# A change to a kernel

A Trainium2 kernel in raw Bass. Each change is traced through the code before it is run; then its result is given, and at the end why.

## The inputs

From the reference program:

~~~python
kernel_name = 'mk_adj_resnorm_d4_adj_256_762a5c'
~~~

The reference program's inputs, by name, type and shape:

~~~text
x: float32 [2708, 256]
adj: float32 [2708, 2708]
L0_gnn_gat_W: float32 [3, 256, 256]
L0_gnn_gat_a: float32 [3, 512, 1]
L0_gnn_edge_Wih: float32 [768, 256]
L0_gnn_edge_Whh: float32 [768, 256]
L0_gnn_edge_bih: float32 [768]
L0_gnn_edge_bhh: float32 [768]
L0_gnn_node_Wih: float32 [768, 256]
L0_gnn_node_Whh: float32 [768, 256]
L0_gnn_node_bih: float32 [768]
L0_gnn_node_bhh: float32 [768]
L1_gnn_W: float32 [256, 256]
L1_gnn_b: float32 [256]
L2_gnn_W: float32 [2, 256, 128]
L2_gnn_a: float32 [2, 256, 1]
L3_gnn_W: float32 [256, 256]
L3_gnn_a_src: float32 [4, 64]
L3_gnn_a_dst: float32 [4, 64]
L3_gnn_bias: float32 [256]
~~~

## The kernel

This version passes the check below. Parts that the changes do not touch are left out, as marked.

~~~python
from contextlib import ExitStack, contextmanager
import numpy as np
import concourse.bass as bass
from concourse import mybir
F32 = mybir.dt.float32
BF16 = mybir.dt.bfloat16
I32 = mybir.dt.int32
U8 = mybir.dt.uint8
ALU = mybir.AluOpType
ACT = mybir.ActivationFunctionType
AX_X = mybir.AxisListType.X
RMAX = bass.bass_isa.ReduceOp.max
P = 128
N = 2708
D = 256
KD = D // P
R = P
R2 = 124
T = -(-N // R)
TAIL = N - (T - 1) * R
RPC = 4
W = RPC * R
CW2 = RPC * R2
CH = -(-T // RPC)
WL = N - (CH - 1) * W
QUADS = T // 4
LOADS = (QUADS + 1) // 2
H0, H2, H3 = 3, 2, 4
C2, C3 = D // H2, D // H3
DQ = P // H3
# ... lines 31 to 36 stand in the diff
NEG = -1e30
EPS = 1e-5
SLOPE = 0.2
class Chain:
    def __init__(self, eng, sem):
        self.eng, self.sem, self.count = eng, sem, 0
    def __call__(self, ins):
        ins.then_inc(self.sem, 1)
        self.count += 1
        self.eng.wait_ge(self.sem, self.count)
    @contextmanager
    def either(self):
        before = self.count
# ... lines 50 to 52 left out
UNITS = CH * T
UNITS3 = CW * T
def kp(t):
    return R if t < T - 1 else TAIL
# ... lines 57 to 60 left out
def blocks2(c):
    rows = min(CW2, N - c * CW2)
# ... lines 63 to 83 left out
def build(nc, x, adj, gat_W, gat_a, e_Wih, e_Whh, e_bih, e_bhh, n_Wih, n_Whh, n_bih, n_bhh,
          W1, b1, W2, a2, W3, a_src, a_dst, b3, out):
    V, S, G, PE = nc.vector, nc.scalar, nc.gpsimd, nc.tensor
    e_rows = nc.dram_tensor("e_rows", (H0, T * R), F32).ap()
    d_rows = nc.dram_tensor("d_rows", (H0, T * R), F32).ap()
    m_rows = nc.dram_tensor("m_rows", (CH, H0 * W), F32).ap()
    r2_rows = nc.dram_tensor("r2_rows", (H2, T * R), F32).ap()
    r3_rows = nc.dram_tensor("r3_rows", (H3, T * R), F32).ap()
    adj_T = nc.dram_tensor("adj_T", (N, N), F32).ap()
# ... lines 93 to 99 stand in the diff
        def sb(*shape, dt=F32):
            n = int(np.prod(shape))
            words = n if dt == F32 else (n + 1) // 2 if dt == BF16 else (n + 3) // 4
            a = arena[:, top[0]:top[0] + words]
            top[0] += words + words % 2
            assert top[0] <= ARENA, top[0]
            if dt != F32:
                a = a.bitcast(dt)[:, 0:n]
            if len(shape) > 1:
                names = "abcd"[:len(shape)]
                a = a.rearrange(f"p ({' '.join(names)}) -> p {' '.join(names)}", **dict(zip(names, shape)))
            return a
        def sem(name):
            return ctx.enter_context(nc.semaphore(name))
        ident = sb(P)
        noteye = sb(P)
        ones = sb(P)
        zrow = sb(BANK, dt=BF16)
        xnat = sb(T, D)
        dn = sb(T)
        rowsum = sb(T)
        mv = sb(T, 2)
# ... lines 122 to 128 stand in the diff
        b1_bc = sb(D)
        b3_bc = sb(D)
        xs = sb(2, D)
        xT = sb(2, KD, P)
# ... lines 133 to 139 stand in the diff
        has_neg = sb(1)
        has_neg_int = has_neg.bitcast(I32)
        stage_base = top[0]
        supT = sb(KD, N)
        esT_at = top[0]
        esT = sb(KD, N)
        e6 = sb(2 * H0, T)
        e_step = sb(H0, T)
        e_neg = sb(H0, T)
        e_tail = sb(3)
        hs_tail = sb(D)
        d_s = sb(P)
        negm = sb(H0, T)
# ... lines 153 to 168 stand in the diff
        a3_bc = sb(2, H3, C3)
        prod = sb(D * H0)
# ... lines 171 to 185 stand in the diff
        g_wn = sb(4, 6, D)
        g_brz = sb(2, 2 * D)
        g_bnh = sb(2, 2 * D)
        sT = sb(2, KD, P)
# ... lines 190 to 198 left out
        top[0] = stage_base
# ... lines 200 to 204 left out
        top[0] = after_mask
# ... lines 206 to 213 left out
        top[0] = stage_base
        proj3 = sb(T, D + 2 * H3)
        g3 = sb(T, H3, DQ)
        rawT3 = sb(RAW3, N)
        after_raw3 = top[0]
        r3_bc = sb(H3, N)
# ... lines 220 to 222 left out
        top[0] = after_raw3
        tmp3 = sb(T, D)
        u3 = sb(T, D)
# ... lines 226 to 232 stand in the diff
        w1T_ok = sem("w1T_ok")
        projs = [[sem(f"l{l}_{s}") for s in ("xt_ps", "xt_ok", "proj_ps", "proj_ok", "sums")] for l in (0, 2, 3)]
        rows = {k: [None] + [sem(f"{k}_{s}") for s in ("ps", "sb", "dram", "bc")[0:3 if k == "d" else 4]] for k in ("e", "d", "r2", "r3")}
        steps = dict(A="transposed diag_ok at_ok mask_ok e21_free summed", C="relu_ok clamp_ok y_ok p_ok")
        rest_bc = {k: sem(f"{k}_rest_bc") for k in ("r2", "r3")}
        sw = {k: dict(blk_in=[sem(f"{k}_blk_in{i}") for i in range(2 if k == "A" else 4)],
                      **{s: sem(f"{k}_{s}") for s in (names + " mm_done acc_free").split()})
# ... lines 240 to 243 left out
        l1_mask, l1_mm, l1_raw, l1_h1, l1_added = (sem(f"l1_{s}") for s in ("mask", "mm", "raw", "h1", "added"))
        l2_scaled, l2_p, l2_mm, l2_read, l2_heads = (sem(f"l2_{s}") for s in ("scaled", "p", "mm", "read", "heads"))
        l3_in = [sem(f"l3_in{i}") for i in range(3)]
# ... lines 247 to 253 stand in the diff
        mbc_in = sem("mbc_in")
        g_in, g_wps, g_wok = sem("g_in"), sem("g_wps"), sem("g_wok")
        g_tps, g_tok, g_ready, g_pre, g_thok, g_tok2, g_nok = (
# ... lines 257 to 264 left out
        elu_in, elu_ok = sem("elu_in"), sem("elu_ok")
        sum_ps, sum_ok = sem("sum_ps"), sem("sum_ok")
        stored = sem("stored")
# ... lines 268 to 277 stand in the diff
            load(eng, dst[0:R, 0:T - 1, :], src[0:(T - 1) * R, :].rearrange("(t p) d -> p t d", p=R), s)
            load(eng, dst[0:TAIL, T - 1, :], src[(T - 1) * R:N, :], s)
        def tl(a, t, nr):
            return a[0:nr, t, :]
        def head_of(n, h):
            c, t = divmod(n, T)
            if t < T - 1:
                return (E[0:R, n % 3, h, 0:wid(c)], m_bc[0:R, c % 2, h, 0:wid(c)], e_neg[0:R, h, t:t + 1], e6[0:R, h, t:t + 1])
            part = slice(h * GAP, (h + 1) * GAP)
            return E[part, n % 3, 0, 0:wid(c)], m_bc[part, c % 2, h, 0:wid(c)], e_tail[part, 1:2], e_tail[part, 0:1]
# ... lines 288 to 294 left out
        def wide_load(sp, i):
            ld = WideLoad(i)
            if i >= 2:
                sp.wait_ge(sw["A"]["transposed"], WideLoad(i - 2).units_after)
                sp.wait_ge(sw["A"]["summed"], i - 1)
            cols = slice(ld.tiles[0] * R, ld.tiles[0] * R + ld.width)
            if ld.c < CH - 1:
                load(sp, ablk[0:R, ld.buf, :, 0:ld.width], adj[ld.c * W:(ld.c + 1) * W, cols].rearrange(
                    "(r p) n -> p r n", p=R), sw["A"]["wide_in"][ld.buf])
            else:
                for r, nr in enumerate(rows_in(ld.c)):
                    load(sp, ablk[0:nr, ld.buf, r, 0:ld.width], adj[ld.c * W + r * R:ld.c * W + r * R + nr, cols],
                         sw["A"]["wide_in"][ld.buf])
        def row_load(sp, i):
            if i:
                sp.wait_ge(b_rowfree, i)
            load(sp, arow[0:kp(i), :], adj[i * R:i * R + kp(i), :], b_in)
# ... lines 312 to 326 left out
        def tail_loads(sp):
            sp.wait_ge(tail_zero, 1)
            col = lambda rows, h: rows[h:h + 1, (T - 1) * R:(T - 1) * R + TAIL].rearrange("a n -> n a")
            for h in range(H0):
                part = slice(h * GAP, h * GAP + TAIL)
                load(sp, hs_tail[part, :], hw_rows[(T - 1) * R:N, h * D:(h + 1) * D], tail_in)
                sp.dma_start(e_tail[part, 0:1], col(e_rows, h), allow_slow_non_contiguous=True).then_inc(tail_in, 16)
                sp.dma_start(e_tail[part, 2:3], col(d_rows, h), allow_slow_non_contiguous=True).then_inc(tail_in, 16)
# ... lines 335 to 355 left out
        def sp_rows(sp, k, dram, heads, bc):
            sp.wait_ge(rows[k][2], 1)
            load(sp, dram.rearrange("h (t p) -> (h t) p", p=R), (d_s if k == "d" else rows_s)[0:heads * T, 0:R], rows[k][3])
            sp.wait_ge(rows[k][3], 16)
            if k in ("r2", "r3"):
                load(sp, bc[:, :, 0:W], dram[:, 0:W].partition_broadcast(P), rows[k][4])
                load(sp, bc[:, :, W:N], dram[:, W:N].partition_broadcast(P), rest_bc[k])
            elif bc is not None:
                for h in range(heads):
                    load(sp, bc[:, h, :], dram[h:h + 1, 0:N].partition_broadcast(P).rearrange("p a n -> p (a n)"),
                         rows[k][4])
# ... lines 367 to 410 stand in the diff
                c, t = divmod(n, T)
                unit_loads(sp, n)
                if c + 1 < CH:
                    i, h = side_slot(c, t)
                    if h == 0 and t:
                        row_load(sp, i)
                    if t == 17 and c + 2 < CH:
                        row_load(sp, (c + 2) * RPC)
# ... lines 419 to 432 left out
            for c in range(CH):
                sp.wait_ge(l2_heads, H2 * sum(len(blocks2(i)) for i in range(c + 1)))
# ... lines 435 to 456 left out
            sp.dma_start(out[0:(T - 1) * R, :].rearrange("(t p) d -> p t d", p=R), xnat[0:R, 0:T - 1, :]).then_inc(stored, 16)
            sp.dma_start(out[(T - 1) * R:N, :], xnat[0:TAIL, T - 1, :]).then_inc(stored, 16)
            sp.wait_ge(stored, 32)
        def pool_diag(pool):
            s = sw["A"]
            for t in range(T):
# ... lines 463 to 467 left out
                b = ablk[0:nr, ld.buf, u, u * R:u * R + nr]
                G.tensor_tensor(b, b, noteye[0:nr, 0:nr], ALU.mult).then_inc(s["diag_ok"], 1)
        @block.gpsimd
        def _(pool):
# ... lines 472 to 474 left out
            G.memset(ident, 0.0)
            link(G.memset(noteye, 1.0))
            G.affine_select(out=ident, in_=ident, compare_op=ALU.not_equal, fill=1.0, base=0, pattern=[[-1, P]],
# ... lines 478 to 489 stand in the diff
            stage_end(pool, "pool")
            for i in range(T):
                pool.wait_ge(b_in, 16 * (i + 1))
                b = arow[0:kp(i), i * R:i * R + kp(i)]
                G.tensor_tensor(b, b, noteye[0:kp(i), 0:kp(i)], ALU.mult).then_inc(b_diag, 1)
# ... lines 495 to 522 left out
        def pe_project(pe, i, wcat, cols):
            xt_ps, xt_ok, proj_ps, proj_ok, _ = projs[i]
            def turn(t):
                if t >= 2:
                    pe.wait_ge(xt_ok, t - 1)
                for kk in range(KD):
                    ins = PE.transpose(psT[t % 2][:, kk * P:kk * P + kp(t)], xnat[0:kp(t), t, kk * P:(kk + 1) * P],
                                       ident[0:kp(t), 0:kp(t)])
                ins.then_inc(xt_ps, 1)
            def product(t):
                pe.wait_ge(xt_ok, t + 1)
                if t >= 2:
                    pe.wait_ge(proj_ok, t - 1)
                for kk in range(KD):
                    for b, (lo, hi) in enumerate(splits(cols)):
                        ins = PE.matmul(bank(2 * (t % 2) + b)[0:kp(t), 0:hi - lo], xT[:, t % 2, kk, 0:kp(t)], wcat[:, kk, lo:hi],
                                        start=kk == 0, stop=kk == KD - 1)
                ins.then_inc(proj_ps, 1)
            def node_sum(t):
                pe.wait_ge(proj_ok, t + 1)
                rhs = proj2[0:kp(t), t, :, 0:C2] if i == 1 else proj3[0:kp(t), t, 0:D]
                return PE.matmul(bank(4)[:, 0:D], ones[0:kp(t), :], rhs, start=t == 0, stop=t == T - 1)
            turn(0)
            for t in range(T):
                if t + 1 < T:
                    turn(t + 1)
                product(t)
                if i and t >= 2:
                    node_sum(t - 2)
            if i:
                node_sum(T - 2)
                node_sum(T - 1).then_inc(sum_ps, 1)
        def splits(cols):
            return [(0, cols)] if cols <= 512 else [(0, 512), (512, cols)]
        def pe_rows(k, src, heads, b=5):
            PE.transpose(bank(b)[0:heads * T, 0:P], src, ident[:, :]).then_inc(rows[k][1], 1)
        def opened(b):
            PE.matmul(bank(b), zrow[:, 0:P], zrow, start=True, stop=True)
# ... lines 561 to 575 stand in the diff
                ld = WideLoad(c * LOADS * 2 + t // 4)
                if n >= 2:
                    pe.wait_ge(s["at_ok"], n - 1)
# ... lines 579 to 582 left out
                for r, nr in enumerate(rows_in(c)):
                    ins = PE.transpose(psT[n % 2][0:kp(t), r * R:r * R + nr],
                                       ablk[0:nr, ld.buf, r, (t % 4) * R:(t % 4) * R + kp(t)], ident[0:nr, 0:nr])
                ins.then_inc(s["transposed"], 1)
            def products_A(n):
                c, t = divmod(n, T)
                k, w, be = kp(t), wid(c), 4 + c % 2
                pe.wait_ge(s["at_ok"], n + 1)
                if t == 0 and c >= 2:
                    pe.wait_ge(s["acc_free"], c - 1)
# ... lines 593 to 600 left out
                for m, lo, wide_u in ((Mp, 0, 2 * H0), (Mm, H0, 2 * H0 + 1)):
                    for r, nr in enumerate(rows_in(c)):
                        ins = PE.matmul(bank(be)[0:nr, r * 21:(r + 1) * 21].rearrange("p (s h) -> p s h", s=3)[:, :, 0:wide_u],
                                        m[0:k, n % 2, r * R:r * R + nr], ub[0:k, t, :, lo:lo + wide_u],
                                        start=False, stop=t == T - 1, skip_group_check=True)
                ins.then_inc(s["mm_done"], 1)
            transposes_A(0)
            for n in range(UNITS):
# ... lines 609 to 617 stand in the diff
                pe.wait_ge(nst_ok, c + 1)
                PE.transpose(bank(6)[0:H0 * nt, 0:P], nst[:, 0:H0 * nt], ident).then_inc(nst_ps, 1)
            maxima_turned(0)
            for n in range(UNITS):
                c, t = divmod(n, T)
                if t == 0 and c >= 2:
                    pe.wait_ge(s["acc_free"], c - 1)
# ... lines 625 to 627 left out
                elif c == 0:
                    pe.wait_ge(tail_in, 16 * 3 * H0)
# ... lines 630 to 694 left out
            def product_h1(t):
                pe.wait_ge(l1_raw, t // RPC + 1)
# ... lines 697 to 715 left out
            for n in range(UNITS):
# ... lines 717 to 722 left out
                for h in range(H2):
                    pe.wait_ge(l2_p, n * H2 + h + 1)
# ... lines 725 to 771 left out
        def act_project(act, i):
            xt_ps, xt_ok, proj_ps, proj_ok, _ = projs[i]
            for t in range(T):
                act.wait_ge(xt_ps, t + 1)
                if t >= 2:
                    act.wait_ge(proj_ps, t - 1)
                S.copy(xT[:, t % 2, :, 0:kp(t)], psT[t % 2][:, 0:D].rearrange("p (k n) -> p k n", k=KD)[:, :, 0:kp(t)]
                       ).then_inc(xt_ok, 1)
            if i:
                act.wait_ge(sum_ps, i)
                S.copy(sum_bc, bank(4)[:, 0:D]).then_inc(sum_ok, 1)
        def act_rows(act, k, heads):
            act.wait_ge(rows[k][1], 1)
            dst, b = (d_s, 4) if k == "d" else (rows_s, 5)
            S.copy(dst[0:heads * T, :], bank(b)[0:heads * T, 0:P]).then_inc(rows[k][2], 1)
        def act_std(act, i):
            act.wait_ge(ln_var, i + 1)
            S.activation(rstd, rstd, ACT.Sqrt).then_inc(ln_std, 1)
        def act_copy_sweep(act):
            s = sw["A"]
            def supports(c):
                act.wait_ge(s["mm_done"], (c + 1) * T)
                S.copy(supT[:, :, c * W:c * W + wid(c)], bank(2 * (c % 2), 2).rearrange("p (f n) -> p f n", f=KD)[:, :, 0:wid(c)]
                       ).then_inc(s["acc_free"], 1)
            for n in range(UNITS):
# ... lines 797 to 801 left out
                S.copy(AT[0:kp(t), n % 4, 0:wid(c)], psT[n % 2][0:kp(t), 0:wid(c)]).then_inc(s["at_ok"], 1)
                if c and t == 1:
                    supports(c - 1)
                act.wait_ge(s["at_ok"], n + 1)
                act.dma_start(adj_T[t * R:t * R + kp(t), c * W:c * W + wid(c)], AT[0:kp(t), n % 4, 0:wid(c)]
                              ).then_inc(at_out[n % 4], 16)
            supports(CH - 1)
            for i in range(4):
# ... lines 810 to 825 stand in the diff
                if general:
                    for q in range(4):
                        act.wait_ge(gen_free, j * 4 + q + 1)
                        load(act, d_bc, d_rows[h:h + 1, q * (N // 4):(q + 1) * (N // 4)].partition_broadcast(P).rearrange(
                            "p a n -> p (a n)"), gen_in)
                act.wait_ge(b_negm, j + 1)
                S.activation(srow[0:kp(i), j % 2, :], srow[0:kp(i), j % 2, :], ACT.Exp, bias=negm[0:kp(i), h, i:i + 1],
                             accum_out=den[0:kp(i), h, i:i + 1]).then_inc(b_exp, 1)
            def denominators(c):
                nt = tiles_in(c)
                act.wait_ge(b_exp, H0 * (c * RPC + nt))
                S.activation(lden[:, 0:H0 * nt].rearrange("p (h t) -> p h t", h=H0), den[:, :, c * RPC:c * RPC + nt], ACT.Ln,
                             scale=float(H0)).then_inc(den_log, 1)
            def maxima_out(c):
                nt = tiles_in(c)
                act.wait_ge(nst_ps, c + 1)
                S.copy(rows_s[0:H0 * nt, :], bank(6)[0:H0 * nt, 0:P]).then_inc(nst_sb, 1)
            def distances(n, general):
                c, t = divmod(n, T)
                if general:
                    act.wait_ge(gen_arg, 2 * n + 2)
                elif t == 0:
# ... lines 848 to 853 stand in the diff
                    out, source, neg, _ = head_of(n, h)
                    S.activation(out, out if general else source, ACT.Relu, bias=neg).then_inc(s["relu_ok"], 1)
            def exponentials(n):
                c, t = divmod(n, T)
                act.wait_ge(s["relu_ok"], (H0 - 1) * (n + 1))
                act.wait_ge(s["clamp_ok"], n + 1)
                e = E[0:R, n % 3, :, 0:wid(c)] if t < T - 1 else E[0:STACK, n % 3, 0, 0:wid(c)]
                S.activation(e, e, ACT.Exp, scale=-1.0).then_inc(s["y_ok"], 1)
            def sums(c):
                act.wait_ge(s["mm_done"], (c + 1) * T)
                S.copy(esT[:, :, c * W:c * W + wid(c)], bank(2 * (c % 2), 2).rearrange("p (f n) -> p f n", f=KD)[:, :, 0:wid(c)]
                       ).then_inc(s["acc_free"], 1)
            def all_units(general):
                if general:
# ... lines 868 to 874 stand in the diff
                for n in range(UNITS):
                    c, t = divmod(n, T)
                    exponentials(n)
                    if n + 1 < UNITS and not general:
# ... lines 879 to 896 left out
            for i in range(4):
                for kk in range(KD):
                    for g0 in (0, 3):
                        act.wait_ge(g_wps, n + 1)
                        S.copy(g_wT[:, i, kk, g0 * P:(g0 + 3) * P], bank(n % 4)[:, 0:3 * P]).then_inc(g_wok, 1)
# ... lines 902 to 909 left out
            for t in range(T):
                nr = kp(t)
                for g in range(2):
# ... lines 913 to 915 left out
                    S.activation(g_th[0:nr], g_rz[0:nr], ACT.Tanh, scale=0.5).then_inc(g_thok, 1)
                    act.wait_ge(g_tok2, 2 * t + g + 1)
                    S.activation(g_n[0:nr], g_t[0:nr], ACT.Tanh).then_inc(g_nok, 1)
# ... lines 919 to 921 left out
            S.activation(degs, degs, ACT.Sqrt).then_inc(deg_out, 1)
# ... lines 923 to 931 left out
            def factors(i, heads):
                act.wait_ge(fg_in, i + 1)
                S.activation(smalls[:, 4:7, 0:heads * T], smalls[:, 0:3, 0:heads * T], ACT.Exp).then_inc(fg_ok, 1)
# ... lines 935 to 937 left out
            for c in range(CH):
                for r, nr in enumerate(blocks2(c)):
                    act.wait_ge(l2_read, c + 1)
                    for h in range(H2):
                        k = r * H2 + h
                        o = tmp[0:nr, c * RPC + r, h * C2:(h + 1) * C2]
                        S.activation(o, o, ACT.Copy, scale=dd2[0:nr, k // 3, k % 3:k % 3 + 1]).then_inc(l2_heads, 1)
# ... lines 945 to 955 left out
            for c in range(CW):
                act.wait_ge(l3_mm, (c + 1) * T)
                for k in range(RAW3):
                    S.copy(rawT3[:, k, c * WW:c * WW + wide(c)], bank(2 * k, 2)[:, 0:wide(c)]).then_inc(l3_read, 1)
# ... lines 960 to 962 left out
        def dve_project(dve, i, pieces):
            _, _, proj_ps, proj_ok, _ = projs[i]
            for t in range(T):
                dve.wait_ge(proj_ps, t + 1)
                for dst, b, lo, hi in pieces:
                    src = bank(2 * (t % 2) + b)[0:kp(t), lo:hi]
                    if len(dst.shape) == 4:
                        src = src.rearrange("p (h f) -> p h f", h=H2)
                    ins = V.tensor_copy(dst[0:kp(t), t], src)
                ins.then_inc(proj_ok, 1)
            dve.wait_ge(proj_ok, T)
        def stats(t):
            return V.bn_stats(bnst[0:kp(t), t, :], xnat[0:kp(t), t, :])
        def dve_norm(dve, link, i, with_stats=True):
# ... lines 977 to 984 left out
            V.tensor_scalar(rstd[0:TAIL, T - 1:T], mv[0:TAIL, T - 1:T, 1], EPS, None, ALU.add).then_inc(ln_var, 1)
# ... lines 986 to 991 left out
        def head_vector(link, wv, av, dst):
            _, hh, ff = wv.shape
            pv = prod[:, 0:hh * ff].rearrange("p (h f) -> p h f", h=hh)
            link(V.tensor_tensor(pv, wv, av, ALU.mult))
            link(V.tensor_reduce(dst, pv, AX_X, ALU.add))
        @block.vector
        def _(dve):
            link = Chain(dve, dve_link)
# ... lines 1000 to 1018 stand in the diff
                    ins = V.tensor_copy(ub[0:nr, ts, part, 0:2 * H0], ur[0:nr, ts])
                link(ins)
                for nr, ts in FULL:
                    V.tensor_copy(ub[0:nr, ts, part, 2 * H0:3 * H0], ub[0:nr, ts, part, 0:H0])
# ... lines 1023 to 1029 stand in the diff
                if ld.k == ld.c:
                    dve.wait_ge(s["diag_ok"], ld.c * RPC + tiles_in(ld.c))
                if ld.c < CH - 1:
                    ins = V.tensor_reduce(rpart[0:R, ld.c * RPC:(ld.c + 1) * RPC, ld.k], ablk[0:R, ld.buf, :, 0:ld.width], AX_X, ALU.add)
                else:
                    for r, nr in enumerate(rows_in(ld.c)):
                        ins = V.tensor_reduce(rpart[0:nr, ld.c * RPC + r, ld.k:ld.k + 1], ablk[0:nr, ld.buf, r, 0:ld.width], AX_X, ALU.add)
                ins.then_inc(s["summed"], 1)
            def scores(c):
                dve.wait_ge(s["mm_done"], (c + 1) * T)
                empty(c, c == CH - 1, bank(4 + c % 2), 21, E21.rearrange("p t s h -> p t (s h)")).then_inc(s["e21_free"], 1)
            for n in range(UNITS):
                c, t = divmod(n, T)
                k, w = kp(t), wid(c)
                dve.wait_ge(s["at_ok"], n + 1)
                if n >= 2:
                    dve.wait_ge(s["mm_done"], n - 1)
                V.tensor_scalar(Mp[0:k, n % 2, 0:w], AT[0:k, n % 4, 0:w], 0.0, None, ALU.is_gt)
                V.tensor_scalar(Mm[0:k, n % 2, 0:w], AT[0:k, n % 4, 0:w], 0.0, None, ALU.is_lt).then_inc(s["mask_ok"], 1)
                if t % 4 == 3 or t == T - 1:
# ... lines 1050 to 1055 stand in the diff
            for nr, ts in FULL:
                V.tensor_reduce(rowsum[0:nr, ts], rpart[0:nr, ts], AX_X, ALU.add)
            for nr, ts in FULL:
                ev = e6[0:nr, :, ts].rearrange("p h t -> p t h")
                link(V.tensor_tensor(ur[0:nr, ts], E21[0:nr, ts, 2, 0:2 * H0], E21[0:nr, ts, 1, 0:2 * H0], ALU.add))
# ... lines 1061 to 1067 stand in the diff
            dve.wait_ge(neg_all, 1)
            link(V.tensor_scalar(cpart[:, 0:1], cmax[:, 0:1], 0.0, None, ALU.is_gt))
            V.tensor_copy(has_neg_int, cpart[:, 0:1])
# ... lines 1071 to 1081 stand in the diff
                    dve.wait_ge(b_diag, i + 1)
                    link(V.tensor_scalar(mbias[0:nr, :], arow[0:nr, :], 0.0, NEG, ALU.is_equal, ALU.mult))
                    if not general:
                        dve.sem_inc(b_rowfree, 1)
# ... lines 1086 to 1088 left out
                link(V.tensor_tensor_reduce(out=srow[0:nr, sl, :], in0=mbias[0:nr, :], in1=e_bc[0:nr, h, :], scale=1.0,
                                            scalar=3 * NEG, op0=ALU.add, op1=ALU.max, accum_out=mrow[0:nr, sl:sl + 1]))
                if general:
                    for q in range(4):
# ... lines 1093 to 1096 left out
                        dve.sem_inc(gen_free, 1)
                    glink(V.tensor_reduce(mrow[0:nr, sl:sl + 1], srow[0:nr, sl, :], AX_X, ALU.max))
                V.tensor_scalar(negm[0:nr, h, i:i + 1], mrow[0:nr, sl:sl + 1], -1.0, None, ALU.mult).then_inc(b_negm, 1)
                if general and h == H0 - 1:
                    dve.sem_inc(b_rowfree, 1)
            def shifts(c):
                nt = tiles_in(c)
                dve.wait_ge(b_negm, H0 * (c * RPC + nt))
                dve.wait_ge(den_log, c + 1)
                flat = lambda a: a[:, 0:H0 * nt].rearrange("p (h t) -> p h t", h=H0)
                V.tensor_tensor(flat(nst), flat(lden), negm[:, :, c * RPC:c * RPC + nt], ALU.subtract).then_inc(nst_ok, 1)
            def arguments(n):
# ... lines 1109 to 1115 left out
                for h in range(H0):
                    if t < T - 1:
                        part, step = slice(0, R), e_step[0:R, h, t:t + 1]
                    else:
                        part = slice(h * GAP, (h + 1) * GAP)
# ... lines 1121 to 1124 left out
                for h in range(H0):
                    out, source, _, _ = head_of(n, h)
                    ins = V.tensor_tensor(out, source, out, ALU.subtract)
                ins.then_inc(gen_arg, 1)
            def clamped(n, general):
# ... lines 1130 to 1137 left out
                out, source, _, score = head_of(n, H0 - 1)
                V.tensor_scalar(out, out if general else source, score, 0.0, ALU.subtract, ALU.max).then_inc(s["clamp_ok"], 1)
            def weighted(n):
# ... lines 1141 to 1144 left out
                if t < T - 1:
                    e, a = E[0:R, n % 3, :, 0:w], strips[n % 4][0:R, 0:w].unsqueeze(1).to_broadcast([R, H0, w])
                else:
                    e, a = E[0:STACK, n % 3, 0, 0:w], strips[n % 4][0:STACK, 0:w]
                V.tensor_tensor(e, e, a, ALU.mult).then_inc(s["p_ok"], 1)
            def all_units(general):
# ... lines 1151 to 1156 stand in the diff
                clamped(0, general)
                for n in range(UNITS):
                    c, t = divmod(n, T)
                    if n + 1 < UNITS and general:
# ... lines 1161 to 1163 left out
                    if n + 1 < UNITS and not general:
# ... lines 1165 to 1170 left out
            with link.either():
                with dve.If(negative != 0):
                    dve.sem_inc(gen_free, 1)
# ... lines 1174 to 1183 left out
            for t in range(T):
                nr = kp(t)
                X = xnat[0:nr, t, :]
                for g in range(2):
                    dve.wait_ge(g_ready, 2 * t + g + 1)
                    V.tensor_tensor(g_rz[0:nr], bank(2 * g)[0:nr], g_brz[0:nr, g], ALU.add)
                    V.tensor_tensor(g_nh[0:nr], bank(2 * g + 1)[0:nr], g_bnh[0:nr, g], ALU.add).then_inc(g_pre, 1)
# ... lines 1191 to 1208 left out
            dve.sem_inc(deg_in, 1)
# ... lines 1210 to 1254 left out
            def factors(i, heads, own, oth):
# ... lines 1256 to 1270 left out
                V.tensor_scalar(sm(2), sm(2), -(1.0 - SLOPE), None, ALU.mult).then_inc(fg_in, 1)
# ... lines 1272 to 1282 left out
            def sums_out(c):
                dve.wait_ge(l2_mm, (c + 1) * T)
                if c:
                    dve.wait_ge(l2_heads, H2 * sum(len(blocks2(i)) for i in range(c)))
# ... lines 1287 to 1304 left out
            dve.wait_ge(rows["r2"][4], 16)
            dve.wait_ge(rest_bc["r2"], 16)
            for n in range(UNITS):
# ... lines 1308 to 1311 left out
                for h in range(H2):
                    V.scalar_tensor_tensor(PM2[0:k, n % 3, h, 0:w], r2_bc[0:k, h, c * CW2:c * CW2 + w],
                                           smalls[0:k, 4, h * T + t:h * T + t + 1], mask2[0:k, t, c * CW2:c * CW2 + w],
                                           ALU.max, ALU.mult).then_inc(l2_p, 1)
# ... lines 1316 to 1344 left out
            dve.wait_ge(rows["r3"][4], 16)
            dve.wait_ge(rest_bc["r3"], 16)
            for n in range(UNITS3):
# ... lines 1348 to 1352 left out
                for h in range(H3):
                    V.scalar_tensor_tensor(PM3[0:k, n % 2, h, 0:w], r3_bc[0:k, h, c * WW:c * WW + w],
                                           smalls[0:k, 4, h * T + t:h * T + t + 1], mask3[0:k, n % 3, 0:w],
                                           ALU.max, ALU.mult).then_inc(l3_p, 1)
# ... lines 1357 to 1361 left out
            for t in range(T):
# ... lines 1363 to 1366 left out
                V.tensor_copy(t4[0:nr, t], bank(t % 4)[0:nr, 0:D].rearrange("p (h c) -> p h c", h=H3)).then_inc(back_ok, 1)
# ... lines 1368 to 1405 left out
~~~

## The check

Each version is built for the chip and then run in the instruction-level simulator with its race detector on. The run must end, and the outputs must be finite and agree with the reference within bounds. A version can fail by a data race, a semaphore race, a deadlock, NaN or inf, wrong values, a read of memory that it has not written, or a refusal by the build. The simulator fills memory that was never written with NaN and refuses most reads of bytes that still belong to an earlier tile.

## Change 1, to the kernel above

~~~diff
--- before.py
+++ after.py
@@ -31,6 +31,8 @@
 GAP = 32
 STACK = H0 * GAP
 RAW3 = D // P + 1
+HWR = 6
+EARLY = 10
 BANK = 512
 WW = 2 * BANK
 CW = -(-N // WW)
@@ -93,7 +95,7 @@
     hw_rows = nc.dram_tensor("hw_rows", (N, H0 * D), F32).ap()
     heads2 = nc.dram_tensor("heads2", (H2 * N, C2), F32).ap()
     with ExitStack() as ctx:
-        ARENA = 53200
+        ARENA = 53208
         arena = ctx.enter_context(nc.sbuf_tensor("arena", [P, ARENA], F32))
         psum = ctx.enter_context(nc.psum_tensor("banks", [P, 8, 512], F32))
         top = [0]
@@ -122,7 +124,8 @@
         rstd = sb(T)
         bnst = sb(T, 6)
         mrow = sb(2)
-        wcat0 = sb(KD, H0 * D + 2 * H0)
+        wcat0 = sb(KD, H0 * D)
+        wa0 = sb(KD, 2 * H0)
         wcat2 = sb(KD, D + 2 * H2)
         wcat3 = sb(KD, D + 2 * H3)
         w1T = sb(KD, D)
@@ -133,7 +136,6 @@
         rows_s = sb(P)
         smalls = sb(8, T * H3)
         sum_bc = sb(D)
-        part = sb(D)
         cpart = sb(H3)
         dflag = sb(T)
         cmax = sb(H3)
@@ -153,16 +155,16 @@
         den = sb(H0, T)
         lden = sb(H0 * RPC)
         nst = sb(H0 * RPC)
+        mbias_at = top[0]
+        mbias = sb(N, dt=BF16)
+        l0_base = top[0]
+        top[0] = mbias_at
         ub = sb(T, 3, 3 * H0 + 1, dt=BF16)
         E21 = sb(T, 3, 2 * H0 + 1)
         rpart = sb(T, LOADS * 2)
         ur = sb(T, 2 * H0)
-        l0_base = top[0]
-        hW = sb(T, H0 * D + 2 * H0)
-        ablk = sb(2, RPC, 4 * R)
-        AT = sb(4, W)
-        Mp = sb(2, W, dt=BF16)
-        Mm = sb(2, W, dt=BF16)
+        assert top[0] <= l0_base
+        top[0] = l0_base
         top[0] = esT_at
         a0_bc = sb(H0, 2, D)
         a2_bc = sb(H2, 2, C2)
@@ -171,15 +173,22 @@
         w1n = sb(KD, D)
         assert top[0] <= esT_at + KD * N
         top[0] = l0_base
-        mbias = wcat0.rearrange("p k n -> p (k n)")[:, 0:N // 2].bitcast(BF16)
         strips = [xs.rearrange("p q d -> p (q d)"), xT.rearrange("p q k n -> p (q k n)"), sb(W), sb(W)]
         d_bc = sb(N // 4)
+        e_bc_at = top[0]
         e_bc = sb(H0, N)
         arow = sb(N)
         srow = sb(2, N)
         m_bc = sb(2, H0, W)
         hs = sb(3, H0 * D)
         E = sb(3, H0, W)
+        hw_ring = E.rearrange("p a h n -> p (a h n)").rearrange("p (q d) -> p q d", q=HWR)
+        top[0] = e_bc_at
+        ablk = sb(2, RPC, 4 * R)
+        AT = sb(4, W)
+        Mp = sb(2, W, dt=BF16)
+        Mm = sb(2, W, dt=BF16)
+        assert top[0] <= e_bc_at + H0 * N
         top[0] = l0_base
         g_wT = sb(4, KD, 3 * D)
         g_bias = sb(4, 3 * D)
@@ -226,7 +235,11 @@
         def bank(i, n=1):
             return psum[:, i:i + n, :].rearrange("p b n -> p (b n)")
         psT = [bank(6), bank(7)]
-        loaded = sem("loaded")
+        x_in = [sem(f"x_in{i}") for i in range(2)]
+        w0_in, late_in, wa_ok = sem("w0_in"), sem("late_in"), sem("wa_ok")
+        u_xt_ps, u_xt_ok, u_mm = sem("u_xt_ps"), sem("u_xt_ok"), sem("u_mm")
+        hw_first, hw_second = sem("hw_first"), sem("hw_second")
+        e6_ok = sem("e6_ok")
         const_ok = sem("const_ok")
         stage_done = sem("stage_done")
         dve_link, act_link, pool_link = sem("dve_link"), sem("act_link"), sem("pool_link")
@@ -247,7 +260,7 @@
         l3_mask, l3_g, l3_scaled, l3_p, l3_mm, l3_read = (sem(f"l3_{s}") for s in ("mask", "g", "scaled", "p", "mm", "read"))
         b_in, b_diag, b_rowfree, b_negm, b_exp = (sem(f"b_{s}") for s in ("in", "diag", "rowfree", "negm", "exp"))
         den_log, nst_ok, nst_ps, nst_sb, m_out = (sem(s) for s in ("den_log", "nst_ok", "nst_ps", "nst_sb", "m_out"))
-        hw_out = sem("hw_out")
+        hw_out = [sem(f"hw_out{i}") for i in range(HWR)]
         tail_zero, tail_in, tail_ready = sem("tail_zero"), sem("tail_in"), sem("tail_ready")
         hs_in = [sem(f"hs_in{i}") for i in range(3)]
         gen_arg, neg_in, neg_all, gen_in, gen_free, gen_link = (sem(s) for s in ("gen_arg", "neg_in", "neg_all", "gen_in", "gen_free", "gen_link"))
@@ -268,10 +281,18 @@
         back_ps, back_ok = sem("back_ps"), sem("back_ok")
         h2_out, h2_back = sem("h2_out"), sem("h2_back")
         barriers = {}
-        def stage_end(eng, name):
+        def arrive(eng, name):
             barriers[name] = barriers.get(name, 0) + 1
             eng.drain().then_inc(stage_done, 1)
+        def all_here(eng, name):
             eng.wait_ge(stage_done, 5 * barriers[name])
+        def stage_end(eng, name):
+            arrive(eng, name)
+            all_here(eng, name)
+        HALF = T // 2
+        def x_ready(eng, t):
+            if t in (0, HALF):
+                eng.wait_ge(x_in[t // HALF], 16 * (1 + t // HALF))
         def load(eng, dst, src, s):
             eng.dma_start(dst, src).then_inc(s, 16)
         def load_nodes(eng, dst, src, s):
@@ -367,44 +388,58 @@
         block = ctx.enter_context(nc.Block())
         @block.sync
         def _(sp):
-            load_nodes(sp, xnat, x, loaded)
+            nodes = lambda lo, hi: x[lo * R:hi * R, :].rearrange("(t p) d -> p t d", p=R)
+            load(sp, xnat[0:R, 0:HALF, :], nodes(0, HALF), x_in[0])
+            for kk in range(KD):
+                load(sp, wcat0[:, kk].rearrange("p (h f) -> p h f", h=H0),
+                     gat_W[:, kk * P:(kk + 1) * P, :].rearrange("h k f -> k h f"), w0_in)
+            flat = lambda a: a.partition_broadcast(P)
+            load(sp, a0_bc.rearrange("p h s f -> p (h s f)"), flat(gat_a.rearrange("h f o -> (h f o)")), w0_in)
+            load(sp, xnat[0:R, HALF:T - 1, :], nodes(HALF, T - 1), x_in[1])
+            load(sp, xnat[0:TAIL, T - 1, :], x[(T - 1) * R:N, :], x_in[1])
+            for i in range(2):
+                wide_load(sp, i)
             for kk in range(KD):
                 f = slice(kk * P, (kk + 1) * P)
-                load(sp, wcat0[:, kk, 0:H0 * D].rearrange("p (h f) -> p h f", h=H0),
-                     gat_W[:, f, :].rearrange("h k f -> k h f"), loaded)
                 load(sp, wcat2[:, kk, 0:D].rearrange("p (h f) -> p h f", h=H2), W2[:, f, :].rearrange("h k f -> k h f"),
-                     loaded)
-                load(sp, wcat3[:, kk, 0:D], W3[f, :], loaded)
-                load(sp, w1n[:, kk, :], W1[f, :], loaded)
-            flat = lambda a: a.partition_broadcast(P)
-            load(sp, a0_bc.rearrange("p h s f -> p (h s f)"), flat(gat_a.rearrange("h f o -> (h f o)")), loaded)
-            load(sp, a2_bc.rearrange("p h s f -> p (h s f)"), flat(a2.rearrange("h f o -> (h f o)")), loaded)
-            load(sp, a3_bc[:, 0].rearrange("p h f -> p (h f)"), flat(a_src.rearrange("h f -> (h f)")), loaded)
-            load(sp, a3_bc[:, 1].rearrange("p h f -> p (h f)"), flat(a_dst.rearrange("h f -> (h f)")), loaded)
-            load(sp, b1_bc, flat(b1), loaded)
-            load(sp, b3_bc, flat(b3), loaded)
+                     late_in)
+                load(sp, wcat3[:, kk, 0:D], W3[f, :], late_in)
+                load(sp, w1n[:, kk, :], W1[f, :], late_in)
+            load(sp, a2_bc.rearrange("p h s f -> p (h s f)"), flat(a2.rearrange("h f o -> (h f o)")), late_in)
+            load(sp, a3_bc[:, 0].rearrange("p h f -> p (h f)"), flat(a_src.rearrange("h f -> (h f)")), late_in)
+            load(sp, a3_bc[:, 1].rearrange("p h f -> p (h f)"), flat(a_dst.rearrange("h f -> (h f)")), late_in)
+            load(sp, b1_bc, flat(b1), late_in)
+            load(sp, b3_bc, flat(b3), late_in)
             diag = bass.AP(adj.tensor, 0, [[N + 1, R], [R * (N + 1), T - 1], [1, 1]])
-            sp.dma_start(dn[0:R, 0:T - 1].unsqueeze(2), diag, allow_slow_non_contiguous=True).then_inc(loaded, 16)
+            sp.dma_start(dn[0:R, 0:T - 1].unsqueeze(2), diag, allow_slow_non_contiguous=True).then_inc(late_in, 16)
             diag_tail = bass.AP(adj.tensor, (T - 1) * R * (N + 1), [[N + 1, TAIL], [1, 1]])
-            sp.dma_start(dn[0:TAIL, T - 1:T], diag_tail, allow_slow_non_contiguous=True).then_inc(loaded, 16)
-            for i in range(2):
-                wide_load(sp, i)
-            stage_end(sp, "sp")
-            stage_end(sp, "sp")
-            load(sp, hw_rows[0:(T - 1) * R, :].rearrange("(t p) d -> p t d", p=R), hW[0:R, 0:T - 1, 0:H0 * D], hw_out)
-            load(sp, hw_rows[(T - 1) * R:N, :], hW[0:TAIL, T - 1, 0:H0 * D], hw_out)
+            sp.dma_start(dn[0:TAIL, T - 1:T], diag_tail, allow_slow_non_contiguous=True).then_inc(late_in, 16)
             for i in range(2, CH * LOADS * 2):
                 wide_load(sp, i)
-            sp.wait_ge(hw_out, 32)
+            row_load(sp, 0)
             stage_end(sp, "sp")
-            row_load(sp, 0)
+            def hw_store(t):
+                nr = kp(t)
+                sp.wait_ge(hw_first, t + 1)
+                sp.wait_ge(hw_second, t + 1)
+                load(sp, hw_rows[t * R:t * R + nr, :], hw_ring[0:nr, t % HWR, :], hw_out[t % HWR])
+            for t in range(3):
+                hw_store(t)
             sp_rows(sp, "e", e_rows, H0, e_bc)
             sp_rows(sp, "d", d_rows, H0, None)
+            for t in range(3, EARLY + 2):
+                hw_store(t)
+            for i in range(1, RPC):
+                row_load(sp, i)
+                for t in range(EARLY - 1 + 3 * i, EARLY + 2 + 3 * i):
+                    hw_store(t)
+            for t in range(EARLY - 1 + 3 * RPC, T):
+                hw_store(t)
+            for i in range(HWR):
+                sp.wait_ge(hw_out[i], 16 * len(range(i, T, HWR)))
             tail_loads(sp)
             for n in range(3):
                 unit_loads(sp, n)
-            for i in range(1, RPC):
-                row_load(sp, i)
             maxima_row(sp, 0)
             row_load(sp, RPC)
             for n in range(3, UNITS):
@@ -478,12 +513,10 @@
                             channel_multiplier=1)
             G.affine_select(out=noteye, in_=noteye, compare_op=ALU.not_equal, fill=0.0, base=0, pattern=[[-1, P]],
                             channel_multiplier=1).then_inc(const_ok, 1)
-            stage_end(pool, "pool")
             G.memset(e6, 0.0)
             G.memset(negm, 0.0)
             G.memset(e_tail, 0.0)
             G.memset(hs_tail, 0.0).then_inc(tail_zero, 1)
-            stage_end(pool, "pool")
             pool_diag(pool)
             pool.wait_ge(neg_in, 1)
             G.partition_all_reduce(cmax[:, 0:1], cpart[:, 0:1], P, RMAX).then_inc(neg_all, 1)
@@ -561,15 +594,26 @@
         @block.tensor
         def _(pe):
             pe.wait_ge(const_ok, 1)
-            pe.wait_ge(loaded, 16 * (2 + 4 * KD + 8))
-            for fo in range(KD):
+            def x_turned(t):
+                x_ready(pe, t)
+                if t >= 2:
+                    pe.wait_ge(u_xt_ok, t - 1)
                 for kk in range(KD):
-                    ins = PE.transpose(bank(4)[:, (kk * KD + fo) * P:(kk * KD + fo + 1) * P],
-                                       w1n[:, fo, kk * P:(kk + 1) * P], ident)
-            ins.then_inc(w1T_ok, 1)
-            stage_end(pe, "pe")
-            pe_project(pe, 0, wcat0, H0 * D + 2 * H0)
-            stage_end(pe, "pe")
+                    ins = PE.transpose(psT[t % 2][:, kk * P:kk * P + kp(t)], xnat[0:kp(t), t, kk * P:(kk + 1) * P],
+                                       ident[0:kp(t), 0:kp(t)])
+                ins.then_inc(u_xt_ps, 1)
+            def x_scored(t):
+                pe.wait_ge(u_xt_ok, t + 1)
+                for kk in range(KD):
+                    ins = PE.matmul(bank(5)[0:kp(t), t * 2 * H0:(t + 1) * 2 * H0], xT[:, t % 2, kk, 0:kp(t)], wa0[:, kk, :],
+                                    start=kk == 0, stop=kk == KD - 1)
+                ins.then_inc(u_mm, 1)
+            x_turned(0)
+            pe.wait_ge(wa_ok, 1)
+            for t in range(T):
+                if t + 1 < T:
+                    x_turned(t + 1)
+                x_scored(t)
             s = sw["A"]
             def transposes_A(n):
                 c, t = divmod(n, T)
@@ -609,9 +653,47 @@
                 if n + 1 < UNITS:
                     transposes_A(n + 1)
                 products_A(n)
-            stage_end(pe, "pe")
-            pe_rows("e", e6[:, 0:H0, :].rearrange("p h t -> p (h t)"), H0)
-            pe_rows("d", e_step.rearrange("p h t -> p (h t)"), H0, 4)
+            arrive(pe, "pe")
+            xt_ps, xt_ok, proj_ps, _, _ = projs[0]
+            pe.wait_ge(s["at_ok"], UNITS)
+            pe.wait_ge(s["acc_free"], CH)
+            def node_turned(t):
+                if t >= 2:
+                    pe.wait_ge(xt_ok, t - 1)
+                for kk in range(KD):
+                    ins = PE.transpose(psT[t % 2][:, kk * P:kk * P + kp(t)], xnat[0:kp(t), t, kk * P:(kk + 1) * P],
+                                       ident[0:kp(t), 0:kp(t)])
+                ins.then_inc(xt_ps, 1)
+            def node_product(t):
+                pe.wait_ge(xt_ok, t + 1)
+                if t >= 2:
+                    pe.wait_ge(hw_first, t - 1)
+                    pe.wait_ge(hw_second, t - 1)
+                for kk in range(KD):
+                    for b, (lo, hi) in enumerate(splits(H0 * D)):
+                        ins = PE.matmul(bank(2 * (t % 2) + b)[0:kp(t), 0:hi - lo], xT[:, t % 2, kk, 0:kp(t)], wcat0[:, kk, lo:hi],
+                                        start=kk == 0, stop=kk == KD - 1)
+                ins.then_inc(proj_ps, 1)
+            node_turned(0)
+            for t in range(T):
+                if t + 1 < T:
+                    node_turned(t + 1)
+                node_product(t)
+                if t == 2:
+                    all_here(pe, "pe")
+                    pe.wait_ge(e6_ok, 1)
+                    pe_rows("e", e6[:, 0:H0, :].rearrange("p h t -> p (h t)"), H0)
+                    pe_rows("d", e_step.rearrange("p h t -> p (h t)"), H0, 4)
+            pe.wait_ge(rows["d"][2], 1)
+            pe.wait_ge(late_in, 16 * (3 * KD + 7))
+            for fo in range(KD):
+                for kk in range(KD):
+                    ins = PE.transpose(bank(4)[:, (kk * KD + fo) * P:(kk * KD + fo + 1) * P],
+                                       w1n[:, fo, kk * P:(kk + 1) * P], ident)
+            ins.then_inc(w1T_ok, 1)
+            pe.wait_ge(xt_ok, T)
+            pe.wait_ge(hw_first, T)
+            pe.wait_ge(hw_second, T)
             s = sw["C"]
             def maxima_turned(c):
                 nt = tiles_in(c)
@@ -810,16 +892,39 @@
                 act.wait_ge(at_out[i], 16 * len(range(i, UNITS, 4)))
         @block.scalar
         def _(act):
-            act.wait_ge(w1T_ok, 1)
-            S.copy(w1T.rearrange("p k f -> p (k f)"), bank(4)[:, 0:KD * D])
-            stage_end(act, "act")
-            act_project(act, 0)
-            stage_end(act, "act")
+            for t in range(T):
+                act.wait_ge(u_xt_ps, t + 1)
+                if t >= 2:
+                    act.wait_ge(u_mm, t - 1)
+                S.copy(xT[:, t % 2, :, 0:kp(t)], psT[t % 2][:, 0:D].rearrange("p (k n) -> p k n", k=KD)[:, :, 0:kp(t)]
+                       ).then_inc(u_xt_ok, 1)
             act_copy_sweep(act)
-            stage_end(act, "act")
+            arrive(act, "act")
+            xt_ps, xt_ok, proj_ps, _, _ = projs[0]
+            def node_copy(t):
+                act.wait_ge(xt_ps, t + 1)
+                if t >= 2:
+                    act.wait_ge(proj_ps, t - 1)
+                S.copy(xT[:, t % 2, :, 0:kp(t)], psT[t % 2][:, 0:D].rearrange("p (k n) -> p k n", k=KD)[:, :, 0:kp(t)]
+                       ).then_inc(xt_ok, 1)
+            def second_part(t):
+                act.wait_ge(proj_ps, t + 1)
+                if t >= HWR:
+                    act.wait_ge(hw_out[t % HWR], 16 * (t // HWR))
+                S.copy(hw_ring[0:kp(t), t % HWR, BANK:H0 * D], bank(2 * (t % 2) + 1)[0:kp(t), 0:H0 * D - BANK]).then_inc(hw_second, 1)
+            def node_step(t):
+                if t + 1 < T:
+                    node_copy(t + 1)
+                second_part(t)
+            node_copy(0)
+            for t in range(3):
+                node_step(t)
+            all_here(act, "act")
             s = sw["C"]
             act_rows(act, "e", H0)
             act_rows(act, "d", H0)
+            for t in range(3, EARLY):
+                node_step(t)
             negative = act.value_load(has_neg_int[0:1, 0:1])
             def weights(i, h, general):
                 j = i * H0 + h
@@ -848,6 +953,9 @@
                     act.wait_ge(mbc_in, 16 * (c + 1))
                 if n >= 3 and not general:
                     act.wait_ge(s["mm_done"], n - 2)
+                if n < 3:
+                    for q in range(2 * n, 2 * n + 2):
+                        act.wait_ge(hw_out[q], 16 * len(range(q, T, HWR)))
                 if t == T - 1 and c == 0:
                     act.wait_ge(tail_ready, 1)
                 for h in range(H0 - 1):
@@ -868,7 +976,11 @@
                     act.wait_ge(rows["d"][3], 16)
                 for i in range(RPC):
                     for h in range(H0):
+                        if EARLY + i * H0 + h < T:
+                            node_step(EARLY + i * H0 + h)
                         weights(i, h, general)
+                act.wait_ge(w1T_ok, 1)
+                S.copy(w1T.rearrange("p k f -> p (k f)"), bank(4)[:, 0:KD * D])
                 denominators(0)
                 maxima_out(0)
                 distances(0, general)
@@ -1000,19 +1112,22 @@
             V.memset(rstd, 1.0)
             V.memset(rowsum, 1.0)
             dve.wait_ge(const_ok, 1)
-            dve.wait_ge(loaded, 16 * (2 + 4 * KD + 8))
+            dve.wait_ge(w0_in, 16 * (KD + 1))
             for kk in range(KD):
-                w0 = wcat0[:, kk, 0:H0 * D].rearrange("p (h f) -> p h f", h=H0)
+                w0 = wcat0[:, kk].rearrange("p (h f) -> p h f", h=H0)
+                for j in range(2):
+                    head_vector(link, w0, a0_bc[:, :, j, :], wa0[:, kk, j * H0:(j + 1) * H0])
+            dve.sem_inc(wa_ok, 1)
+            def late_vectors(i):
+                kk, j = divmod(i, 2)
                 w2 = wcat2[:, kk, 0:D].rearrange("p (h f) -> p h f", h=H2)
                 w3 = wcat3[:, kk, 0:D].rearrange("p (h f) -> p h f", h=H3)
-                for j in range(2):
-                    head_vector(link, w0, a0_bc[:, :, j, :], wcat0[:, kk, H0 * D + j * H0:H0 * D + (j + 1) * H0])
-                    head_vector(link, w2, a2_bc[:, :, j, :], wcat2[:, kk, D + j * H2:D + (j + 1) * H2])
-                    head_vector(link, w3, a3_bc[:, j], wcat3[:, kk, D + j * H3:D + (j + 1) * H3])
-            stage_end(dve, "dve")
-            dve_project(dve, 0, ((hW[:, :, 0:512], 0, 0, 512), (hW[:, :, 512:], 1, 0, H0 * D + 2 * H0 - 512)))
+                dve.wait_ge(late_in, 16 * (3 * KD + 7))
+                head_vector(link, w2, a2_bc[:, :, j, :], wcat2[:, kk, D + j * H2:D + (j + 1) * H2])
+                head_vector(link, w3, a3_bc[:, j], wcat3[:, kk, D + j * H3:D + (j + 1) * H3])
+            dve.wait_ge(u_mm, T)
             for nr, ts in FULL:
-                ins = V.tensor_copy(ur[0:nr, ts], hW[0:nr, ts, H0 * D:])
+                ins = V.tensor_copy(ur[0:nr, ts], bank(5)[0:nr, 0:T * 2 * H0].rearrange("p (t u) -> p t u", t=T)[:, ts])
             link(ins)
             for part in range(3):
                 for nr, ts in FULL:
@@ -1023,7 +1138,6 @@
                     V.memset(ub[0:nr, ts, part, 3 * H0:], 1.0)
                     ins = V.tensor_tensor(ur[0:nr, ts], ur[0:nr, ts], ub[0:nr, ts, part, 0:2 * H0], ALU.subtract)
                 link(ins)
-            stage_end(dve, "dve")
             s = sw["A"]
             def row_sums(ld):
                 dve.wait_ge(s["wide_in"][ld.buf], ld.landed)
@@ -1050,6 +1164,8 @@
                     row_sums(WideLoad(c * LOADS * 2 + t // 4))
                 if c and t == 1:
                     scores(c - 1)
+                if c == 1 and t in (6, 9, 13, 17):
+                    late_vectors((6, 9, 13, 17).index(t))
             scores(CH - 1)
             dve.wait_ge(s["e21_free"], CH)
             dve.wait_ge(s["summed"], CH * LOADS * 2)
@@ -1061,7 +1177,7 @@
                 link(V.tensor_tensor(ur[0:nr, ts], ur[0:nr, ts], E21[0:nr, ts, 0, 0:2 * H0], ALU.add))
                 link(V.scalar_tensor_tensor(ev, ur[0:nr, ts], SLOPE, ur[0:nr, ts], ALU.mult, ALU.max))
             V.tensor_tensor(e_step, e6[:, H0:2 * H0, :], e6[:, 0:H0, :], ALU.subtract)
-            V.tensor_scalar(e_neg, e6[:, 0:H0, :], -1.0, None, ALU.mult)
+            V.tensor_scalar(e_neg, e6[:, 0:H0, :], -1.0, None, ALU.mult).then_inc(e6_ok, 1)
             link(V.tensor_reduce(cpart[:, 0:1], E21[:, 0:T - 1, 0, 2 * H0], AX_X, ALU.max))
             V.tensor_tensor(cpart[0:TAIL, 0:1], cpart[0:TAIL, 0:1], E21[0:TAIL, T - 1, 0, 2 * H0:], ALU.max
                             ).then_inc(neg_in, 1)
@@ -1071,11 +1187,16 @@
             stage_end(dve, "dve")
             V.memset(den.rearrange("p h t -> p (h t)"), 1.0)
             s = sw["C"]
+            def first_part(t):
+                dve.wait_ge(projs[0][2], t + 1)
+                if t >= HWR:
+                    dve.wait_ge(hw_out[t % HWR], 16 * (t // HWR))
+                V.tensor_copy(hw_ring[0:kp(t), t % HWR, 0:BANK], bank(2 * (t % 2))[0:kp(t)]).then_inc(hw_first, 1)
+            for t in range(EARLY):
+                first_part(t)
             dve.wait_ge(rows["e"][4], 16 * H0)
             negative = dve.value_load(has_neg_int[0:1, 0:1])
             glink = Chain(dve, gen_link)
-            dve.wait_ge(tail_in, 16 * 3 * H0)
-            V.tensor_scalar(e_tail[:, 1:2], e_tail[:, 0:1], -1.0, None, ALU.mult).then_inc(tail_ready, 1)
             def row_head(i, h, general):
                 j, nr = i * H0 + h, kp(i)
                 if h == 0:
@@ -1151,6 +1272,12 @@
                 for i in range(RPC):
                     for h in range(H0):
                         row_head(i, h, general)
+                        if EARLY + i * H0 + h < T:
+                            first_part(EARLY + i * H0 + h)
+                for q in range(HWR):
+                    dve.wait_ge(hw_out[q], 16 * len(range(q, T, HWR)))
+                dve.wait_ge(tail_in, 16 * 3 * H0)
+                V.tensor_scalar(e_tail[:, 1:2], e_tail[:, 0:1], -1.0, None, ALU.mult).then_inc(tail_ready, 1)
                 shifts(0)
                 if general:
                     arguments(0)
~~~

### Trace

1. The hunks, in order.
 - Constants: `HWR = 6`, `EARLY = 10`, ARENA 53200 to 53208.
 - Buffers: `wcat0` is split, with a new `wa0`. `part` and `hW` go. `mbias` now overlays `ub`/`E21`/`rpart`/`ur`, and `ablk`/`AT`/`Mp`/`Mm` overlay `e_bc`. `hw_ring` is a view of `E`.
 - Semaphores: `loaded` becomes `x_in`, `w0_in`, `late_in`. `hw_out` becomes six. New are `wa_ok`, `u_*`, `hw_first`, `hw_second`, `e6_ok`. `stage_end` is split into `arrive` and `all_here`.
 - SP: loads reordered, ring stores added, row and tail loads moved.
 - Pool: two barriers removed.
 - PE: x scores in bank 5; the projection moves after sweep A on banks 0-3, 6, 7; w1 transposes come later on bank 4.
 - ACT: node copies, ring second parts, E waits, late w1T copy.
 - DVE: `wa0`, late vectors, `ur` from bank 5, ring first parts, later `e_tail` negation.

2. Space. N=2708, T=22, TAIL=20, CH=6, QUADS=5, LOADS=3. The fixed buffers up to `has_neg` end at word 12280. `supT` and `esT` add 10832, giving 23112. The small arrays through `nst` reach 23920, and `mbias` (1354) puts `l0_base` at 25274. The C set adds 1024+678+8124+2708+5416+3072+2304+4608 = 27934, which makes 53208. The assertion `top[0] <= ARENA` holds with equality. In bytes that is 212832, against about 208 KiB usable in the Trainium skill's SBUF page. It fits.

3. Overlays. `ub` 330 + `E21` 462 + `rpart` 132 + `ur` 132 = 1056, at most 1354. `ablk` 4096 + `AT` 2048 + `Mp` 512 + `Mm` 512 = 7168, at most 8124. The ring needs 6*768 = 4608 = `E`. Slots 2n and 2n+1 are exactly `E[:, n]` (1536 words). `arow` lies beyond `e_bc`, so the early `row_load(sp, 0)` touches no A buffer.

4. Load counts. `x_in[0]` gets 16 and the wait at t=0 is 16. `x_in[1]` gets two loads and the wait at t=11 is 32. `w0_in`: KD+1 = 3 loads, wait 48. `late_in`: 3*KD = 6, then a2, two a3, b1, b3 and two diagonals = 7, matching `16 * (3 * KD + 7)`. All are full-count waits. PE's read of `wcat0` is ordered through `wa_ok`, which DVE raises after waiting on `w0_in`.

5. Could the bank 5 scores be lost? Each t writes columns 6t to 6t+5, the last at 131, and closes its group before the next `start`. Clearing bits leaves data alone by the skill's PSUM page. DVE reads after `u_mm` reaches 22. Bank 5 reopens for c=1, and sweep A's mask increments from DVE come after that read. The exact PE wait on masks is in omitted lines, but `at_ok` slots of the AT ring and `Mp` imply its consumption. `psT` reuse by `transposes_A(0)` follows `pe.wait_ge(u_xt_ok, t + 1)` at t=21.

6. Pool without its barriers. Does DVE's write of `e6` race with `G.memset(e6, 0.0)`? DVE's `row_sums` waits for `diag_ok`, raised by Pool instructions after the memsets. The skill calls the Pool queue strict FIFO, per Q7 core. An instruction completes only when all eight cores are done, and each core did its memset share first. This closes.

7. Barrier. Each engine now arrives once at the end of A. PE and ACT arrive, do early work, then wait for 5. PE's `arrive` drains after its reads of `ablk`, `Mp`, `ub`; ACT has waited on `at_out`. SP loads `e_bc` and DVE writes `mbias` only after full barriers, so both overlays are safe. ACT's early ring writes hit `E`, untouched in A.

8. Does the early projection deadlock? Products 0 and 1 need only ACT copies. Product 2 waits `hw_first` 1, raised by DVE after its barrier. That barrier needs PE and ACT arrivals already made. ACT's `node_step(2)` needs `xt_ps` 4 and `proj_ps` 3; PE turns tile 3 before product 2. Then PE issues the rows into banks 5 and 4, and ACT copies them. No cycle.

9. Ring, middle trips. `second_part(6)` waits `hw_out[0]` 16: store 0 comes before `sp_rows`. `second_part(9)` needs store 3, after `sp_rows`, whose `rows` semaphores ACT has raised by then. Stores up to 11 need `first_part(11)`, after `row_head(0,1)`, which uses only arow 0. SP then runs `row_load(1)` with `b_rowfree` 1. In the general case that increment follows `row_head(0,2)`, which the held row already serves. Stores 12-14 need `first_part(14)` after `row_head(1,1)`, served by row 1. The next pass repeats this for 15-17 and rows 2.

10. ACT against DVE. ACT runs `node_step(10+j)` and then `weights(j)`; DVE runs `row_head(j)` and then `first_part(10+j)`. `first_part(10+j)` needs product 10+j, whose xT copy is in `node_step(9+j)`, ahead of `weights(j-1)`. ACT's wait `b_negm` j+1 is met before `first_part(10+j)`. At j=11, t=21 needs store 15, which follows `row_load(2)` and `b_rowfree` 2. The 12 steps cover tiles 10 to 21 exactly. SP stores 18-20 and then `range(21, 22)`.

11. PSUM sharing in the projection. DVE reads bank 2(t%2), ACT the next one. PE rewrites them at t+2 after both `hw_first` and `hw_second` reach t+1. Starting banks 0-3 waits `acc_free` 6, and psT waits `at_ok` 132. Bank 4 for w1 waits `rows["d"][2]`; ACT waits `w1T_ok` before reading. Bank 6 for maxima follows `xt_ok` 22.

12. Is `E` overwritten while stores still read it? ACT's `distances` n=0,1,2 waits the full counts of `hw_out[2n]` and `hw_out[2n+1]`; DVE waits all six before `shifts(0)` or `arguments(0)`. SP waits all six before `tail_loads` and the `hs` loads read `hw_rows`. Strip 1 aliases xT, and its load follows those same waits, hence the last product. At most one store per slot semaphore is in flight, so no count is ambiguous.

13. Late vectors run at c=1 in `prod`, `a2_bc`, `a3_bc` inside `esT`, which is not written until C's `sums`. w1n is read by PE before C's products. `tail_ready` now follows the row heads; ACT's tail distance comes after its weights, so it is met. `e_step` and `e6` precede `e6_ok` on DVE.

14. Weighing: no fault was found. The riskiest access is the ring inside `E`, closed by the six `hw_out` waits and `act.wait_ge(hw_out[q], 16 * len(range(q, T, HWR)))`. Residual doubt lies in omitted lines that might still use removed names or waits, and in the exact space fit. The forecast is a pass.

Verdict before the run: it passes the check (chance of passing: 84 in 100).

### Result

The version failed with a data race.

~~~text
RaceCondition: Single-core race (core 0)
READ(arena) without proper synchronization with prior op WRITE(arena) which is Pool instruction #11, but this READ is only synchronized with Pool instructions through #8.
Prior Instruction I-1475 :  PL TensorScalarAffineSelect out=[dt.float32@arena_set+128:[[53208, 128], [1, 128]]] in=[R[Pool_zero], dt.float32@arena_set+128:[[53208, 128], [1, 128]]] base=0 pattern=[[-1, 128]] channel_multiplier=1 compare_op=AluOpType.not_equal fill_value=nan  update:S[const_ok]++1
Current Instruction I-1481 :  PL TensorTensor wait:S[A_blk_in0]>=16 out=[dt.float32@arena_set+26976:[[53208, 128], [1, 128]]] in=[dt.float32@arena_set+26976:[[53208, 128], [1, 128]], dt.float32@arena_set+128:[[53208, 128], [1, 128]]] op=AluOpType.mult  update:S[A_diag_ok]++1
~~~

## Trying a fix

Pool's own TensorTensor I-1481 in `pool_diag` reads `noteye` (`arena_set+128`), which the AffineSelect I-1475, Pool #11, writes with `const_ok` as its increment. The reader waits only for `A_blk_in0` at 16, which a load raises, so Pool is known complete only through #8, likely the linked memset. Step 6 checked `e6` and took queue order as closing everything. The change removed both `stage_end(pool, "pool")` calls, whose drain and wait had ordered this read. The repair must make Pool wait for a completion at or after #11. Waiting for `tail_zero`, raised by the last of the four memsets, covers the select and also the memsets of `e6`, `negm`, `e_tail` and `hs_tail` before any `diag_ok`; `const_ok` would cover only the select. Later diagonal products follow the same wait.

~~~diff
--- before.py
+++ after.py
@@ -518,4 +518,5 @@
             G.memset(e_tail, 0.0)
             G.memset(hs_tail, 0.0).then_inc(tail_zero, 1)
+            pool.wait_ge(tail_zero, 1)
             pool_diag(pool)
             pool.wait_ge(neg_in, 1)
~~~

`tail_zero` rises once, from an instruction issued just before the wait, so the wait can neither hang nor miscount, and SP's wait on it is unaffected. It puts both selects and all memsets before the first diagonal product. No space changes. The remaining risk is a second fault behind this early stop, in the ring inside `E`, the bank 5 scores or the split barrier; the recount of those found none. Chance of passing: 80 in 100.

The patched version passed the check.

The patched version passed: the reported read is now ordered. It was not run on a chip. Waiting on `tail_zero` cures the fault but orders more than that read needs: four more memsets must complete, so their overlap with the first product is given up. That #8 is the linked memset rests on left-out lines. No hunk was tested alone.

## Why change 1 failed

The race detector does not count Pool program order alone as synchronization. Before the change, the drain and the `stage_done` wait of the two removed `stage_end(pool, "pool")` calls protected the read of `noteye`.

On a chip (not run) harm is unlikely. The Trainium skill's GPSIMD page names the danger as reading partitions that a different core wrote. Both operands start at partition 0 here, so each core reads what it wrote itself.

The trace in hindsight. Step 6 went wrong. It considered Pool without its barriers but asked only whether DVE's write of `e6` races with `G.memset(e6, 0.0)`. It did not ask what Pool itself later reads. Its argument from the queue serves an engine that waits on a Pool increment; the check does not take it to order one Pool instruction's read after another's write. It left out the GPSIMD page's warning that completion gates only what waits on the semaphore.

The `link(...)` around the `noteye` memset was a printed sign that Pool orders its own dependent instructions with waits.

Step 7 counted the barrier from the end of sweep A and did not list what the removed ones had covered. Step 14 then named the ring as the riskiest access. The space sum of step 2, the load counts of step 4 and the ring trips of step 9 hold on recount, and the patched version, which keeps them, passed.

To carry over. When a barrier is removed from a Pool stream, list each tile that Pool wrote before it and reads or writes after it. For the check, find a wait or an explicit drain in between that covers the completion of that write or of a later Pool compute instruction. A wait on a DMA that was not itself ordered after the write does not cover it.
